# Pool carrier instructions ahead of the indirect DMAs in the expert phase

A Trainium2 kernel in raw Bass, reviewed for correctness before it was run.

## The reference

~~~python
import numpy as np
import jax
import jax.numpy as jnp
def _softmax(x, axis=-1):
    return jax.nn.softmax(x, axis=axis)
def _gelu(x):
    return jax.nn.gelu(x, approximate=True)
def _silu(x):
    return jax.nn.silu(x)
def _sigmoid(x):
    return jax.nn.sigmoid(x)
def _layernorm(x, axis=-1, eps=1e-05):
    m = jnp.mean(x, axis=axis, keepdims=True)
    v = jnp.var(x, axis=axis, keepdims=True)
    return (x - m) / jnp.sqrt(v + eps)
def _scatter_add(tgt, idx, src, axis=0):
    return tgt.at[idx].add(src)
def _segment_sum(src, seg, n):
    return jax.ops.segment_sum(src, seg, n)
kernel_name = 'mk_seq_preln_d1_jaxref_r4_9fee1b'
def setup_inputs(seed: int=0):
    np.random.seed(seed)
    _w = jnp.asarray
    def _L0_attn_setup():
        import jax, jax.numpy as jnp
        import numpy as np
        from jax import lax
        B, T, HID, NH = (4, 512, 256, 16)
        D = HID // NH
        LN_EPS = 1e-05
        NORM_EPS = 1e-06
        key = jax.random.key(seed)
        ks = jax.random.split(key, 3)
        s = 0.02
        return {'x': jax.random.normal(ks[0], (B, T, HID), jnp.float32), 'ln_g': jnp.ones((HID,), jnp.float32), 'ln_b': jnp.zeros((HID,), jnp.float32), 'w_qkvb': jax.random.normal(ks[1], (HID, 4 * HID), jnp.float32) * s, 'b_qkvb': jnp.zeros((4 * HID,), jnp.float32), 'w_out': jax.random.normal(ks[2], (HID, HID), jnp.float32) * s, 'b_out': jnp.zeros((HID,), jnp.float32)}
    _L0_attn_in = _L0_attn_setup()
    def _L0_ffn_setup():
        import jax, jax.numpy as jnp
        import numpy as np
        B, S, D = (1, 512, 256)
        E, K, F = (64, 8, 192)
        SF = 192
        C = 128
        ROUTED_SCALE = 1.0
        def _moe_forward(x, router_w, w_gate, w_up, w_down, ws_gate_up, ws_down):
            T = x.shape[0]
            logits = x.astype(jnp.float32) @ router_w.T
            probs = jax.nn.softmax(logits, axis=-1)
            topk_w, topk_ids = jax.lax.top_k(probs, K)
            topk_w = topk_w / jnp.sum(topk_w, axis=-1, keepdims=True)
            topk_w = topk_w.astype(x.dtype)
            N = T * K
            flat_e = topk_ids.reshape(-1)
            flat_w = topk_w.reshape(-1)
            tok = jnp.arange(N) // K
            onehot = flat_e[:, None] == jnp.arange(E)[None, :]
            pos = jnp.cumsum(onehot, axis=0)[jnp.arange(N), flat_e] - 1
            valid = pos < C
            idx = jnp.where(valid, flat_e * C + pos, E * C)
            x_buf = jnp.zeros((E * C + 1, x.shape[1]), x.dtype).at[idx].set(x[tok])
            xb = x_buf[:E * C].reshape(E, C, -1)
            g = jnp.einsum('ecd,edf->ecf', xb, w_gate)
            u = jnp.einsum('ecd,edf->ecf', xb, w_up)
            h = jax.nn.silu(g) * u
            y = jnp.einsum('ecf,efd->ecd', h, w_down).reshape(E * C, -1)
            safe = jnp.where(valid, idx, 0)
            contrib = y[safe] * (flat_w * valid.astype(flat_w.dtype))[:, None]
            routed = jax.ops.segment_sum(contrib, tok, num_segments=T)
            routed = routed * ROUTED_SCALE
            gu = x @ ws_gate_up
            sg, su = (gu[:, :SF], gu[:, SF:])
            shared = jax.nn.silu(sg) * su @ ws_down
            return routed + shared
        key = jax.random.key(seed)
        ks = jax.random.split(key, 7)
        w = 0.02
        return {'hidden_states': jax.random.normal(ks[0], (B, S, D), jnp.float32), 'router_w': jax.random.normal(ks[1], (E, D), jnp.float32) * w, 'w_gate': jax.random.normal(ks[2], (E, D, F), jnp.float32) * w, 'w_up': jax.random.normal(ks[3], (E, D, F), jnp.float32) * w, 'w_down': jax.random.normal(ks[4], (E, F, D), jnp.float32) * w, 'ws_gate_up': jax.random.normal(ks[5], (D, 2 * SF), jnp.float32) * w, 'ws_down': jax.random.normal(ks[6], (SF, D), jnp.float32) * w}
    _L0_ffn_in = _L0_ffn_setup()
    _d = {'L0_attn_x': _L0_attn_in['x'], 'L0_attn_ln_g': _L0_attn_in['ln_g'], 'L0_attn_ln_b': _L0_attn_in['ln_b'], 'L0_attn_w_qkvb': _L0_attn_in['w_qkvb'], 'L0_attn_b_qkvb': _L0_attn_in['b_qkvb'], 'L0_attn_w_out': _L0_attn_in['w_out'], 'L0_attn_b_out': _L0_attn_in['b_out'], 'L0_ffn_router_w': _L0_ffn_in['router_w'], 'L0_ffn_w_gate': _L0_ffn_in['w_gate'], 'L0_ffn_w_up': _L0_ffn_in['w_up'], 'L0_ffn_w_down': _L0_ffn_in['w_down'], 'L0_ffn_ws_gate_up': _L0_ffn_in['ws_gate_up'], 'L0_ffn_ws_down': _L0_ffn_in['ws_down']}
    _x0 = _d['L0_attn_x']
    _d['L0_attn_x'] = jax.random.normal(jax.random.fold_in(jax.random.key(seed), 1), (8, 1024, 256), dtype=_x0.dtype)
    del _x0
    return _d
def reference(L0_attn_x, L0_attn_ln_g, L0_attn_ln_b, L0_attn_w_qkvb, L0_attn_b_qkvb, L0_attn_w_out, L0_attn_b_out, L0_ffn_router_w, L0_ffn_w_gate, L0_ffn_w_up, L0_ffn_w_down, L0_ffn_ws_gate_up, L0_ffn_ws_down):
    def _L0_attn_ref(x, ln_g, ln_b, w_qkvb, b_qkvb, w_out, b_out):
        import jax, jax.numpy as jnp
        import numpy as np
        from jax import lax
        B, T, HID, NH = (4, 512, 256, 16)
        D = HID // NH
        LN_EPS = 1e-05
        NORM_EPS = 1e-06
        b, t = x.shape[:2]
        mu = jnp.mean(x, axis=-1, keepdims=True)
        var = jnp.mean((x - mu) ** 2, axis=-1, keepdims=True)
        normed = (x - mu) * lax.rsqrt(var + LN_EPS) * ln_g + ln_b
        proj = normed @ w_qkvb + b_qkvb
        q, k, v, beta_pre = jnp.split(proj, 4, axis=-1)
        beta = jax.nn.sigmoid(beta_pre)
        def heads(a):
            return a.reshape(b, t, NH, D).transpose(1, 0, 2, 3)
        q, k, v, beta = (heads(q), heads(k), heads(v), heads(beta))
        k = k / jnp.maximum(jnp.linalg.norm(k, axis=-1, keepdims=True), NORM_EPS)
        S0 = jnp.zeros((b, NH, D, D), x.dtype)
        def step(S, inp):
            q_t, k_t, v_t, beta_t = inp
            retrieval = jnp.einsum('bhij,bhj->bhi', S, k_t)
            S = S + jnp.einsum('bhi,bhj->bhij', beta_t * (v_t - retrieval), k_t)
            o_t = jnp.einsum('bhij,bhj->bhi', S, q_t)
            return (S, o_t)
        _, out_t = lax.scan(step, S0, (q, k, v, beta))
        scan_out = out_t.transpose(1, 0, 2, 3).reshape(b, t, NH * D)
        return x + scan_out @ w_out + b_out
    def _L0_ffn_ref(hidden_states, router_w, w_gate, w_up, w_down, ws_gate_up, ws_down):
        import jax, jax.numpy as jnp
        import numpy as np
        B, S, D = (1, 512, 256)
        E, K, F = (64, 8, 192)
        SF = 192
        C = 128
        ROUTED_SCALE = 1.0
        def _moe_forward(x, router_w, w_gate, w_up, w_down, ws_gate_up, ws_down):
            T = x.shape[0]
            logits = x.astype(jnp.float32) @ router_w.T
            probs = jax.nn.softmax(logits, axis=-1)
            topk_w, topk_ids = jax.lax.top_k(probs, K)
            topk_w = topk_w / jnp.sum(topk_w, axis=-1, keepdims=True)
            topk_w = topk_w.astype(x.dtype)
            N = T * K
            flat_e = topk_ids.reshape(-1)
            flat_w = topk_w.reshape(-1)
            tok = jnp.arange(N) // K
            onehot = flat_e[:, None] == jnp.arange(E)[None, :]
            pos = jnp.cumsum(onehot, axis=0)[jnp.arange(N), flat_e] - 1
            valid = pos < C
            idx = jnp.where(valid, flat_e * C + pos, E * C)
            x_buf = jnp.zeros((E * C + 1, x.shape[1]), x.dtype).at[idx].set(x[tok])
            xb = x_buf[:E * C].reshape(E, C, -1)
            g = jnp.einsum('ecd,edf->ecf', xb, w_gate)
            u = jnp.einsum('ecd,edf->ecf', xb, w_up)
            h = jax.nn.silu(g) * u
            y = jnp.einsum('ecf,efd->ecd', h, w_down).reshape(E * C, -1)
            safe = jnp.where(valid, idx, 0)
            contrib = y[safe] * (flat_w * valid.astype(flat_w.dtype))[:, None]
            routed = jax.ops.segment_sum(contrib, tok, num_segments=T)
            routed = routed * ROUTED_SCALE
            gu = x @ ws_gate_up
            sg, su = (gu[:, :SF], gu[:, SF:])
            shared = jax.nn.silu(sg) * su @ ws_down
            return routed + shared
        b, s, d = hidden_states.shape
        x = hidden_states.reshape(-1, d)
        out = _moe_forward(x, router_w, w_gate, w_up, w_down, ws_gate_up, ws_down)
        return out.reshape(b, s, d)
    x = L0_attn_x
    x = x + _L0_attn_ref(_layernorm(x, axis=-1), L0_attn_ln_g, L0_attn_ln_b, L0_attn_w_qkvb, L0_attn_b_qkvb, L0_attn_w_out, L0_attn_b_out)
    x = x + _L0_ffn_ref(_layernorm(x, axis=-1), L0_ffn_router_w, L0_ffn_w_gate, L0_ffn_w_up, L0_ffn_w_down, L0_ffn_ws_gate_up, L0_ffn_ws_down)
    return x
_drawn_inputs = setup_inputs
def setup_inputs(seed=0):
    import zlib
    import numpy as np
    out = dict(_drawn_inputs(seed))
    spreads = {'L0_attn_ln_g': (1.0, 0.6),
     'L0_attn_ln_b': (0.0, 0.8),
     'L0_attn_b_qkvb': (0.0, 0.318),
     'L0_attn_b_out': (0.0, 0.1)}
    factors = {'L0_ffn_router_w': 8.0,
     'L0_ffn_w_gate': 8.0,
     'L0_ffn_w_up': 8.0,
     'L0_ffn_w_down': 8.0,
     'L0_ffn_ws_gate_up': 7.707,
     'L0_ffn_ws_down': 7.739}
    for name, (base, spread) in spreads.items():
        noise = np.random.default_rng([zlib.crc32(name.encode()), seed]).standard_normal(out[name].shape)
        drawn = base * np.exp(spread * noise) if base else spread * noise
        out[name] = jnp.asarray(drawn.astype(out[name].dtype))
    for name, factor in factors.items():
        out[name] = (out[name] * factor).astype(out[name].dtype)
    return out
~~~

## The kernel before

This version passed the check below.

Parts that the change does not touch are left out, as marked.

~~~python
import concourse.bass as bass
from concourse import mybir
from contextlib import ExitStack
F32 = mybir.dt.float32
BF16 = mybir.dt.bfloat16
U32 = mybir.dt.uint32
ALU = mybir.AluOpType
ACT = mybir.ActivationFunctionType
AX = mybir.AxisListType
B, T, D = 8, 1024, 256
NH, HD = 16, 16
NT = B * T
P = 128
TILES = NT // P
BT = T // P
KC = D // P
GT = 4
GN = GT * P
GROUPS = TILES // GT
PROJ = 4 * D
PC = PROJ // P
E, TOPK, CAP, F = 64, 8, 128, 192
FH = F // 2
ROW = D + E
EPS, NORM_EPS = 1e-5, 1e-6
WIN = 128
NWIN = T // WIN
U = 16
HU = U // 2
# ... lines 30 to 38 left out
def build(nc, x, ln_g, ln_b, w_qkvb, b_qkvb, w_out, b_out, router_w, w_gate, w_up, w_down, ws_gate_up,
          ws_down, out):
    scratch = [nc.dram_tensor(n, s, F32, kind="Internal").ap() for n, s in (
# ... lines 42 to 44 left out
    with ExitStack() as keep:
        def sb(name, shape, dt=F32):
            return keep.enter_context(nc.sbuf_tensor(name, shape, dt))
# ... lines 48 to 62 left out
def row_moments(v, link, m):
    half = lambda i: m["stats"][:, :, i]
    link(v.tensor_tensor(m["mu"][:], half(1), half(4), ALU.add))
    link(v.tensor_tensor(m["tmp"][:], half(1), half(4), ALU.subtract))
    link(v.tensor_scalar(m["mu"][:], m["mu"][:], 0.5, None, ALU.mult))
    link(v.tensor_scalar(m["tmp"][:], m["tmp"][:], 0.5, None, ALU.mult))
    link(v.tensor_tensor(m["tmp"][:], m["tmp"][:], m["tmp"][:], ALU.mult))
    link(v.tensor_tensor(m["var"][:], half(2), half(5), ALU.add))
    link(v.scalar_tensor_tensor(m["var"][:], m["var"][:], 1.0 / D, m["tmp"][:], ALU.mult, ALU.add))
def moments(nc, m, x):
    with ExitStack() as c:
        x_in, stat, chain, need_sqrt, have_sqrt, id0 = (
            c.enter_context(nc.semaphore("mo_" + n)) for n in ("x_in", "stat", "chain", "need_sqrt", "have_sqrt", "id0"))
        eps = c.enter_context(nc.sbuf_tensor("mo_eps", [P, 1], F32))
# ... lines 77 to 83 left out
        def _(pool):
            pool.memset(m["ident"][:], 0.0).then_inc(id0, 1)
            pool.wait_ge(id0, 1)
            pool.affine_select(out=m["ident"][:], in_=m["ident"][:], compare_op=ALU.not_equal, fill=1.0,
                               base=0, pattern=[[-1, P]], channel_multiplier=1).then_inc(id0, 1)
        @block.scalar
        def _(act):
# ... lines 91 to 95 left out
        def _(v):
# ... lines 97 to 116 left out
            link(v.scalar_tensor_tensor(m["shift1"][:], m["mu"][:], -1.0, m["r1"][:], ALU.mult, ALU.mult))
            link(v.tensor_scalar(m["rs1"][:], m["r1"][:], 1.0, None, ALU.add))
def project(nc, m, ln_g, ln_b, w_qkvb, b_qkvb, lanes_dram):
    with ExitStack() as c:
        def sb(name, shape, dt=F32):
            return c.enter_context(nc.sbuf_tensor("pj_" + name, shape, dt))
        def sem(name):
            return c.enter_context(nc.semaphore("pj_" + name))
        W = sb("w_qkvb_sb", [P, KC, PROJ])
        bias, gain, off = sb("bias", [P, PC]), sb("gain", [P, KC]), sb("off", [P, KC])
        xh, nT, stage = sb("xh", [P, GT, D]), sb("nT", [P, 2, KC, GN]), sb("stage", [P, 2, PC, GN])
        tp = [c.enter_context(nc.psum_tensor(f"pj_tp{k}", [P, GN], F32)) for k in range(KC)]
        pj = [c.enter_context(nc.psum_tensor(f"pj_pj{k}", [P, GN], F32)) for k in range(4)]
# ... lines 130 to 132 left out
        LOADS = 4 * (KC + 2) + 2
# ... lines 134 to 157 left out
        def _(v):
            v.wait_ge(w_in, 16 * LOADS)
            with v.Fori(0, B) as b:
                for s in range(2):
                    v.wait_ge(tp_ready, b * 2 + s)
                    for r in range(GT):
                        n = b * BT + (s * GT + r)
                        v.tensor_scalar(xh[:, r, :], m["x"][:, bass.ds(n, 1), :].rearrange("p o d -> p (o d)"),
                                        m["r12"][:, bass.ds(n, 1)], m["shift"][:, bass.ds(n, 1)],
                                        ALU.mult, ALU.add).then_inc(xh_ready, 1)
                    v.wait_ge(stored[s], b * 16)
                    for k in range(4):
                        v.wait_ge(pj_ready, b * 16 + (8 * s + k + 1))
                        v.tensor_scalar(stage[:, s, k, :], pj[k][:], bias[:, k:k + 1], None,
                                        ALU.add).then_inc(dve_out, 1)
        @block.scalar
        def _(act):
# ... lines 175 to 208 left out
def scan(nc, m, lanes_dram, scan_dram):
    with ExitStack() as c:
        def sb(name, shape, dt=F32):
            return c.enter_context(nc.sbuf_tensor("sc_" + name, shape, dt))
        def sem(name):
            return c.enter_context(nc.semaphore("sc_" + name))
        lanes = sb("lanes", [P, 2, 4, HD, WIN])
        S = sb("S", [P, U, HD, HD])
        prod, outer = sb("prod", [P, HD, HD]), sb("outer", [P, HD, HD])
        ret, diff, u = sb("ret", [P, HD]), sb("diff", [P, HD]), sb("u", [P, HD])
        SQ = sb("SQ", [P, 2, HU, HD * HD])
        sq, norm = sb("sq", [P, HD, WIN]), sb("norm", [P, WIN])
        ow = sb("ow", [P, 2, HD, WIN])
        carrier = sb("carrier", [P, 3])
        red = [c.enter_context(nc.psum_tensor(f"sc_red{k}", [P, 512], F32)) for k in range(2)]
        step, sq_ready, ss_ready, norm_ready, prep, SQ_ready, SQ_used, ow_ready, beta_ready, carrier_set = map(sem, (
# ... lines 225 to 229 left out
        OPS = 6
# ... lines 231 to 283 left out
        def _(pool):
            pool.memset(carrier[:, 2:3], 0.0).then_inc(carrier_set, 1)
            pool.wait_ge(carrier_set, 1)
            pool.memset(SQ[:], 0.0).then_inc(SQ_ready, 2)
            pool.wait_ge(SQ_ready, 2)
            with pool.Fori(0, NWIN // 2) as p:
                for s in range(2):
                    w = p * 2 + s
                    pool.wait_ge(loaded[s], p * 16 + 16)
                    pool.tensor_tensor(carrier[:, 1:2], carrier[:, 2:3], carrier[:, 2:3], ALU.add)
                    with pool.Fori(0, WIN // U) as it:
                        for h in range(2):
# ... lines 296 to 304 left out
        def _(v):
            v.memset(S[:, U - 1], 0.0).then_inc(step, 1)
            with v.Fori(0, NWIN // 2) as p:
                for s in range(2):
                    w = p * 2 + s
                    K = lanes[:, s, k_]
                    v.wait_ge(sq_ready, w + 1)
                    v.tensor_reduce(norm[:], sq[:].rearrange("p j t -> p t j"), AX.X, ALU.add).then_inc(ss_ready, 1)
                    v.wait_ge(norm_ready, w + 1)
                    v.tensor_scalar(norm[:], norm[:], NORM_EPS, None, ALU.max).then_inc(prep, 1)
# ... lines 315 to 319 left out
                    v.wait_ge(beta_ready, w + 1)
                    v.memset(carrier[:, 0:1], 0.0)
                    with v.Fori(0, WIN // U) as it:
                        for i in range(U):
# ... lines 324 to 329 left out
                            v.wait_ge(step, n + 1)
                            v.tensor_reduce(ret[:], prod[:], AX.X, ALU.add).then_inc(step, 1)
                            v.wait_ge(step, n + 2)
                            v.tensor_tensor(diff[:], lanes[:, s, v_, :, at].rearrange("p i o -> p (i o)"), ret[:],
# ... lines 334 to 341 left out
                            if i % HU == 0:
                                v.wait_ge(SQ_ready, w * 16 + it * 2 + (1 + i // HU))
                            v.tensor_tensor(new, old, outer[:], ALU.add).then_inc(step, 1)
def attn_out(nc, m, scan_dram, w_out, b_out):
    with ExitStack() as c:
        def sb(name, shape, dt=F32):
            return c.enter_context(nc.sbuf_tensor("ao_" + name, shape, dt))
        def sem(name):
            return c.enter_context(nc.semaphore("ao_" + name))
        W, brow, ones = sb("w_out_sb", [P, KC, D]), sb("brow", [1, D]), sb("ones", [1, P])
        oT, eps = sb("oT", [P, 2, KC, GN]), sb("eps", [P, 1])
        ps = [c.enter_context(nc.psum_tensor(f"ao_ps{k}", [P, 512], F32)) for k in range(4)]
# ... lines 354 to 391 left out
        def _(v):
# ... lines 393 to 395 left out
            with v.Fori(0, B) as b:
                for r in range(BT):
# ... lines 398 to 400 left out
                    v.wait_ge(y_ready, n + 1)
                    v.tensor_tensor(xt, xt, ps[r % GT][:, 0:D], ALU.add).then_inc(chain, 1)
                    v.wait_ge(chain, n + 1)
                    v.bn_stats(m["stats"][:, bass.ds(n, 1), :].rearrange("p o s -> p (o s)"), xt).then_inc(stat, 1)
# ... lines 405 to 411 left out
def route(nc, m, router_w, ws_gate_up, ws_down, rows_dram, counts_dram, ends_dram, out):
    with ExitStack() as c:
        def sb(name, shape, dt=F32):
            return c.enter_context(nc.sbuf_tensor("rt_" + name, shape, dt))
        def sem(name):
            return c.enter_context(nc.semaphore("rt_" + name))
        RW, RT = sb("router_rows", [E, D]), sb("router_T", [P, KC, E])
        GU, DN = sb("shared_gu", [P, KC, 2 * F]), sb("shared_dn", [FH, 2, D])
# ... lines 420 to 423 left out
        cnt, tot = sb("cnt", [E, 2, GT, P]), sb("tot", [E, TILES])
        wsum, carrier = sb("wsum", [P, GT]), sb("carrier", [P, 1])
        th, act_in = sb("th", [FH, 2, GN]), sb("act_in", [FH, 2, GN])
        zero, onesE = sb("zero", [P, ROW]), sb("onesE", [E, TILES])
        tp = [c.enter_context(nc.psum_tensor(f"rt_tp{k}", [P, GN], F32)) for k in range(KC)]
        lg = c.enter_context(nc.psum_tensor("rt_lg", [P, GT, P], F32))
        cp = c.enter_context(nc.psum_tensor("rt_cp", [E, 2, 512], F32))
        gu = [c.enter_context(nc.psum_tensor(f"rt_gu{k}", [P, GN], F32)) for k in range(3)]
        names = ("w_in consts h_ready tp_ready hT_ready lg_ready mx ex_ready topk mask_ready cp_ready cnt_ready "
                 "gate_ready up_ready th_ready t_done a_done dn_ready x_done chain tail_sem id0 rt0 group_chain").split()
        q = {n: sem(n) for n in names}
        rows_out, cnt_out, base_out = ([sem(f"{n}{s}") for s in range(2)] for n in ("rows_out", "cnt_out", "base_out"))
# ... lines 436 to 447 left out
                    g = b * 2 + s
                    sp.wait_ge(q["mask_ready"], g + 1)
                    sp.dma_start(rows_dram.rearrange("(n p) f -> p n f", p=P)[:, bass.ds(g * GT, GT), :],
                                 rows[:, s]).then_inc(rows_out[s], 16)
                    sp.wait_ge(q["cnt_ready"], g + 1)
                    sp.dma_start(counts_dram.rearrange("(e n) t -> e n t", e=E)[:, bass.ds(g * GT, GT), :],
                                 cnt[:, s]).then_inc(cnt_out[s], 16)
                    sp.wait_ge(q["x_done"], g * GT + GT)
                    sp.dma_start(out.rearrange("(n p) f -> p n f", p=P)[:, bass.ds(g * GT, GT), :],
                                 m["x"][:, bass.ds(g * GT, GT), :]).then_inc(base_out[s], 16)
            sp.wait_ge(q["chain"], 1)
            sp.dma_start(ends_dram.rearrange("o (e n) -> (o e) n", e=E), tot[:]).then_inc(q["tail_sem"], 16)
            sp.wait_ge(q["tail_sem"], 48)
            for s in range(2):
                for x in (rows_out, cnt_out, base_out):
                    sp.wait_ge(x[s], 16 * B)
        @block.gpsimd
        def _(pool):
            pool.memset(zero[:], 0.0).then_inc(q["consts"], 1)
            pool.memset(onesE[:], 1.0).then_inc(q["consts"], 1)
            pool.memset(trif[:], 2.0).then_inc(q["id0"], 1)
            pool.wait_ge(q["id0"], 1)
            pool.affine_select(out=trif[:, 0:P], in_=trif[:, 0:P], compare_op=ALU.is_ge, fill=0.0, base=0,
                               pattern=[[1, P]], channel_multiplier=-1).then_inc(q["id0"], 1)
            pool.wait_ge(q["id0"], 2)
            pool.tensor_tensor(trif[:, 0:P], trif[:, 0:P], m["ident"][:], ALU.subtract).then_inc(q["id0"], 1)
            pool.wait_ge(q["id0"], 3)
            pool.tensor_copy(tri[:], trif[:]).then_inc(q["consts"], 1)
        @block.tensor
        def _(pe):
            pe.wait_ge(q["w_in"], 48)
            for k in range(KC):
                last = pe.transpose(tp[k][:, 0:E], RW[:, k * P:(k + 1) * P], m["ident"][0:E, 0:E])
            last.then_inc(q["rt0"], 1)
            pe.wait_ge(q["rt0"], 3)
            pe.wait_ge(q["consts"], 3)
            with pe.Fori(0, B) as b:
                for s in range(2):
                    g = b * 2 + s
                    pe.wait_ge(q["hT_ready"], g * 2)
                    pe.wait_ge(q["h_ready"], g * GT + GT)
                    for r in range(GT):
                        for k in range(KC):
                            last = pe.transpose(tp[k][:, r * P:(r + 1) * P], rows[:, s, r, k * P:(k + 1) * P],
                                                m["ident"][:])
                    last.then_inc(q["tp_ready"], 1)
                    pe.wait_ge(q["hT_ready"], g * 2 + 2)
                    pe.wait_ge(q["ex_ready"], g * GT)
                    for r in range(GT):
                        for k in range(KC):
                            last = pe.matmul(lg[:, r, 0:E], hT[:, s, k, r * P:(r + 1) * P], RT[:, k, :],
                                             start=k == 0, stop=k == KC - 1)
                    last.then_inc(q["lg_ready"], 1)
                    for f in range(2):
                        pe.wait_ge(q["t_done"], g * 2 + f)
                        for j in range(KC):
                            last = pe.matmul(gu[0][0:FH, :], GU[:, j, f * FH:(f + 1) * FH], hT[:, s, j, :],
                                             start=j == 0, stop=j == KC - 1)
                        last.then_inc(q["gate_ready"], 1)
                        pe.wait_ge(q["a_done"], g * 2 + f)
                        for j in range(KC):
                            last = pe.matmul(gu[1][0:FH, :], GU[:, j, F + f * FH:F + (f + 1) * FH], hT[:, s, j, :],
                                             start=j == 0, stop=j == KC - 1)
                        last.then_inc(q["up_ready"], 1)
                    pe.wait_ge(q["mask_ready"], g + 1)
                    pe.wait_ge(q["cnt_ready"], g)
                    for r in range(GT):
                        last = pe.matmul(cp[:, r // 2, (r % 2) * 256:(r % 2) * 256 + P + 1], mask[:, r, :], tri[:],
                                         start=True, stop=True)
                    last.then_inc(q["cp_ready"], 1)
                    pe.wait_ge(q["a_done"], g * 2 + 2)
                    for r in range(GT):
                        h = r % 2
                        pe.wait_ge(q["x_done"], g * GT + r)
                        for f in range(2):
                            last = pe.matmul(gu[2][:, 0:D], act_in[:, f, r * P:(r + 1) * P], DN[:, f, :],
                                             start=f == 0, stop=f == 1)
                        last.then_inc(q["dn_ready"], 1)
        @block.scalar
        def _(act):
            act.wait_ge(q["rt0"], 1)
            for k in range(KC):
                act.copy(RT[:, k, :], tp[k][:, 0:E]).then_inc(q["rt0"], 1)
            with act.Fori(0, B) as b:
                for s in range(2):
                    g = b * 2 + s
                    act.wait_ge(rows_out[s], b * 16)
                    for r in range(GT):
                        n = b * BT + (s * GT + r)
                        act.activation(rows[:, s, r, 0:D], m["x"][:, bass.ds(n, 1), :].rearrange("p o d -> p (o d)"),
                                       ACT.Identity, bias=m["shift1"][:, bass.ds(n, 1)], scale=m["r1"][:, bass.ds(n, 1)]
                                       ).then_inc(q["h_ready"], 1)
                    act.wait_ge(q["tp_ready"], g + 1)
                    for k in range(KC):
                        act.copy(hT[:, s, k, :], tp[k][:]).then_inc(q["hT_ready"], 1)
                    for r in range(GT):
                        act.wait_ge(q["mx"], g * GT + GT)
                        act.activation(ex[:, r, :], lg[:, r, 0:E], ACT.Exp, bias=neg[:, r:r + 1]
                                       ).then_inc(q["ex_ready"], 1)
                    for f in range(2):
                        act.wait_ge(q["gate_ready"], g * 2 + (f + 1))
                        act.wait_ge(q["t_done"], g * 2)
                        act.activation(th[:, f, :], gu[0][0:FH, :], ACT.Tanh, scale=0.5).then_inc(q["th_ready"], 1)
                    act.wait_ge(q["cp_ready"], g + 1)
                    act.wait_ge(cnt_out[s], b * 16)
                    act.copy(tot[:, bass.ds(g * GT, GT)].rearrange("e (a r) -> e a r", r=2),
                             cp[:].rearrange("e a (r t) -> e a r t", r=2)[:, :, :, P]).then_inc(q["topk"], 1)
                    act.copy(cnt[:, s].rearrange("e (a r) t -> e a r t", r=2),
                             cp[:].rearrange("e a (r t) -> e a r t", r=2)[:, :, :, 0:P]).then_inc(q["cnt_ready"], 1)
        @block.vector
        def _(v):
            L = 9
            cs = q["group_chain"]
            with v.Fori(0, B) as b:
                for s in range(2):
                    g = b * 2 + s
                    link2 = Chain(v, cs, g * L)
                    v.wait_ge(q["lg_ready"], g + 1)
                    v.memset(carrier[:], 0.0)
                    for r in range(GT):
                        last = v.max(m8[:, r, :], lg[:, r, 0:E])
                    link2(last)
                    v.wait_ge(q["ex_ready"], g * GT)
                    link2(v.tensor_scalar(neg[:], m8[:, :, 0], -1.0, None, ALU.mult))
                    v.nop().then_inc(q["mx"], GT)
                    v.wait_ge(q["ex_ready"], g * GT + GT)
                    v.memset(carrier[:], 0.0)
                    for r in range(GT):
                        last = v.max(e8[:, r, :], ex[:, r, :])
                    link2(last)
                    link2(v.tensor_reduce(wsum[:], e8[:], AX.X, ALU.add))
                    link2(v.reciprocal(wsum[:], wsum[:]))
                    v.memset(carrier[:], 0.0)
                    for r in range(GT):
                        last = v.match_replace(rep[:, r, :], e8[:, r, :], ex[:, r, :], -1.0)
                    link2(last)
                    v.wait_ge(q["cp_ready"], g)
                    link2(v.tensor_scalar(mask[:], rep[:], 0.0, None, ALU.is_lt))
                    link2(v.tensor_tensor(ex[:], ex[:], mask[:], ALU.mult))
                    link2(v.tensor_tensor(rows[:, s, :, D:ROW], ex[:],
                                          wsum[:].rearrange("p (r o) -> p r o", o=1).broadcast_to([P, GT, E]), ALU.mult))
                    v.nop().then_inc(q["mask_ready"], 1)
                    for f in range(2):
                        v.wait_ge(q["th_ready"], g * 2 + (f + 1))
                        v.scalar_tensor_tensor(th[:, f, :], th[:, f, :], 1.0, gu[0][0:FH, :], ALU.add, ALU.mult
                                               ).then_inc(q["t_done"], 1)
                        v.wait_ge(q["t_done"], g * 2 + (f + 1))
                        v.wait_ge(q["up_ready"], g * 2 + (f + 1))
                        v.wait_ge(q["dn_ready"], g * GT)
                        v.scalar_tensor_tensor(act_in[:, f, :], th[:, f, :], 0.5, gu[1][0:FH, :], ALU.mult, ALU.mult
                                               ).then_inc(q["a_done"], 1)
                    for r in range(GT):
                        n = b * BT + (s * GT + r)
                        xt = m["x"][:, bass.ds(n, 1), :].rearrange("p o d -> p (o d)")
                        v.wait_ge(q["dn_ready"], n + 1)
                        v.tensor_tensor(xt, xt, gu[2][:, 0:D], ALU.add).then_inc(q["x_done"], 1)
            v.wait_ge(q["topk"], groups)
            v.wait_ge(q["consts"], 2)
            v.tensor_scalar(tot[:], tot[:], 0.5, None, ALU.mult).then_inc(cs, 1)
            v.wait_ge(cs, groups * L + 1)
            v.tensor_tensor_scan(tot[:], onesE[:], tot[:], 0.0, ALU.mult, ALU.add).then_inc(q["chain"], 1)
def experts(nc, w_gate, w_up, w_down, rows_dram, counts_dram, ends_dram, out):
    R = 4
    with ExitStack() as c:
        def sb(name, shape, dt=F32):
            return c.enter_context(nc.sbuf_tensor("ex_" + name, shape, dt))
        def sem(name):
            return c.enter_context(nc.semaphore("ex_" + name))
        ident = sb("ident2", [P, P])
        ends, le = sb("ends", [P, E, TILES]), sb("le", [P, E, TILES])
        slot, tok = sb("slot", [P, 1]), sb("tok", [P, P])
        tile_of, first, none, goal = sb("tile_of", [P, E]), sb("first", [P, E]), sb("none", [P, E]), sb("goal", [P, E])
        row_f, base = sb("row_f", [P, E]), sb("base", [P, E])
        row_id, tok_id = sb("row_id", [P, E], U32), sb("tok_id", [P, E], U32)
        eoff = sb("eoff", [P, E])
        row_cur, tok_cur = sb("row_cur", [P, R], U32), sb("tok_cur", [P, R], U32)
        vr, junk, pos = sb("vr", [P, R, P]), sb("junk", [P, R, P]), sb("pos", [P, R])
        WGU, WD = sb("wgu", [P, R, 2, KC, F]), sb("wd", [FH, R, 2, D])
        xg, xT = sb("xg", [P, R, ROW]), sb("xT", [P, 2, KC, P])
        th, t2, aT, yw = sb("th", [FH, 2, 2, P]), sb("t2", [FH, 2, 2, P]), sb("aT", [FH, 2, 2, P]), sb("yw", [P, R, D])
        tp = [c.enter_context(nc.psum_tensor(f"ex_tp{k}", [P, 512], F32)) for k in range(2)]
        gu = [c.enter_context(nc.psum_tensor(f"ex_gu{k}", [P, 4, P], F32)) for k in range(2)]
        yp = [c.enter_context(nc.psum_tensor(f"ex_yp{k}", [P, 512], F32)) for k in range(2)]
        names = ("ends_in consts chain ids row_copied pos_done pos_copied tok_copied tp_ready xT_ready gu_ready "
                 "th_ready t2_ready a_ready y_ready yw_ready id0").split()
        q = {n: sem(n) for n in names}
        w_in, v_in, x_in, added = ([sem(f"{n}{s}") for s in range(R)] for n in ("w_in", "v_in", "x_in", "added"))
        block = c.enter_context(nc.Block())
        @block.sync
        def _(sp):
            sp.dma_start(ends[:].rearrange("p e n -> p (e n)"), ends_dram.broadcast_to([P, E * TILES])).then_inc(q["ends_in"], 16)
            with sp.Fori(0, E // R) as it:
                for s in range(R):
                    e = it * R + s
                    sp.wait_ge(q["y_ready"], it * R)
                    for g, w in enumerate((w_gate, w_up)):
                        sp.dma_start(WGU[:, s, g], w[bass.ds(e, 1)].rearrange("o (k p) f -> p (o k) f", p=P)
                                     ).then_inc(w_in[s], 16)
                    sp.dma_start(WD[:, s], w_down[bass.ds(e, 1)].rearrange("o (k p) f -> p (o k) f", p=FH)
                                 ).then_inc(w_in[s], 16)
        @block.gpsimd
        def _(pool):
            pool.memset(ident[:], 0.0).then_inc(q["id0"], 1)
            pool.wait_ge(q["id0"], 1)
            pool.affine_select(out=ident[:], in_=ident[:], compare_op=ALU.not_equal, fill=1.0,
                               base=0, pattern=[[-1, P]], channel_multiplier=1).then_inc(q["consts"], 1)
            pool.iota(slot[:], pattern=[[0, 1]], base=0, channel_multiplier=1,
                      allow_small_or_imprecise_dtypes=True).then_inc(q["consts"], 1)
            pool.iota(tok[:], pattern=[[1, P]], base=0, channel_multiplier=0,
                      allow_small_or_imprecise_dtypes=True).then_inc(q["consts"], 1)
            pool.iota(eoff[:], pattern=[[TILES, E]], base=0, channel_multiplier=0,
                      allow_small_or_imprecise_dtypes=True).then_inc(q["consts"], 1)
            with pool.Fori(0, E // R) as it:
                for s in range(R):
                    pool.wait_ge(q["row_copied"], it * R + (s + 1))
                    pool.wait_ge(q["pos_done"], it * R)
                    pool.indirect_dma_start(
                        out=vr[:, s], out_offset=None, in_=counts_dram,
                        in_offset=bass.IndirectOffsetOnAxis(ap=row_cur[:, s:s + 1], axis=0),
                        bounds_check=E * TILES - 1).then_inc(v_in[s], 16)
            with pool.Fori(0, E // R) as it:
                for s in range(R):
                    pool.wait_ge(q["tok_copied"], it * R + (s + 1))
                    pool.wait_ge(q["yw_ready"], it * R)
                    pool.indirect_dma_start(
                        out=xg[:, s], out_offset=None, in_=rows_dram,
                        in_offset=bass.IndirectOffsetOnAxis(ap=tok_cur[:, s:s + 1], axis=0),
                        bounds_check=NT + P - 1).then_inc(x_in[s], 16)
                for s in range(R):
                    pool.wait_ge(q["yw_ready"], it * R + (s + 1))
                    if s:
                        pool.wait_ge(added[s - 1], it * 16 + 16)
                    else:
                        pool.wait_ge(added[R - 1], it * 16)
                    pool.indirect_dma_start(
                        out=out, out_offset=bass.IndirectOffsetOnAxis(ap=tok_cur[:, s:s + 1], axis=0),
                        in_=yw[:, s], in_offset=None, bounds_check=NT + P - 1, compute_op=ALU.add
                    ).then_inc(added[s], 16)
            pool.wait_ge(added[R - 1], 16 * (E // R))
        @block.tensor
        def _(pe):
            pe.wait_ge(q["consts"], 1)
            with pe.Fori(0, E // R) as it:
                for s in range(R):
                    d = s % 2
                    e = it * R + s
                    pe.wait_ge(x_in[s], it * 16 + 16)
                    if s >= 2:
                        pe.wait_ge(q["xT_ready"], e - 1)
                    else:
                        pe.wait_ge(q["xT_ready"], it * R)
                    for k in range(KC):
                        last = pe.transpose(tp[d][:, k * P:(k + 1) * P], xg[:, s, k * P:(k + 1) * P], ident[:])
                    last.then_inc(q["tp_ready"], 1)
                    pe.wait_ge(w_in[s], it * 48 + 48)
                    pe.wait_ge(q["xT_ready"], e + 1)
                    pe.wait_ge(q["a_ready"], e - 1 if s >= 2 else it * R)
                    for g in range(2):
                        for f in range(2):
                            for k in range(KC):
                                last = pe.matmul(gu[d][0:FH, g * 2 + f, :], WGU[:, s, g, k, f * FH:(f + 1) * FH],
                                                 xT[:, d, k, :], start=k == 0, stop=k == KC - 1)
                    last.then_inc(q["gu_ready"], 1)
                    pe.wait_ge(q["a_ready"], e + 1)
                    pe.wait_ge(q["yw_ready"], e - 1 if s >= 2 else it * R)
                    for f in range(2):
                        last = pe.matmul(yp[d][:, 0:D], aT[:, d, f, :], WD[:, s, f, :], start=f == 0, stop=f == 1)
                    last.then_inc(q["y_ready"], 1)
        @block.scalar
        def _(act):
            with act.Fori(0, E // R) as it:
                for s in range(R):
                    d = s % 2
                    e = it * R + s
                    act.wait_ge(q["tp_ready"], e + 1)
                    act.wait_ge(q["gu_ready"], e - 1 if s >= 2 else it * R)
                    act.copy(xT[:, d].rearrange("p k t -> p (k t)"), tp[d][:, 0:KC * P]).then_inc(q["xT_ready"], 1)
                    act.wait_ge(q["gu_ready"], e + 1)
                    act.wait_ge(q["t2_ready"], e - 1 if s >= 2 else it * R)
                    act.activation(th[:, d], gu[d][0:FH, 0:2, :], ACT.Tanh, scale=0.5).then_inc(q["th_ready"], 1)
                    act.wait_ge(q["y_ready"], e + 1)
                    act.wait_ge(added[s], it * 16)
                    act.activation(yw[:, s], yp[d][:, 0:D], ACT.Copy, scale=xg[:, s, bass.ds(e + D, 1)]
                                   ).then_inc(q["yw_ready"], 1)
        @block.vector
        def _(v):
            link = Chain(v, q["chain"])
            v.wait_ge(q["ends_in"], 16)
            v.wait_ge(q["consts"], 4)
            sc = slot[:, 0:1]
            link(v.tensor_scalar(le[:], ends[:], sc, None, ALU.is_le))
            link(v.tensor_reduce(tile_of[:], le[:], AX.X, ALU.add))
            link(v.tensor_tensor(le[:], le[:], ends[:], ALU.mult))
            link(v.tensor_reduce(first[:], le[:], AX.X, ALU.max))
            link(v.tensor_scalar(none[:], tile_of[:], float(TILES), None, ALU.is_ge))
            link(v.tensor_scalar(goal[:], first[:], sc, -2.0, ALU.subtract, ALU.mult))
            link(v.tensor_scalar(goal[:], goal[:], 1.0, None, ALU.add))
            link(v.scalar_tensor_tensor(goal[:], none[:], -4.0 * NT, goal[:], ALU.mult, ALU.add))
            link(v.tensor_scalar(row_f[:], tile_of[:], float(TILES - 1), None, ALU.min))
            link(v.tensor_tensor(row_f[:], row_f[:], eoff[:], ALU.add))
            link(v.tensor_copy(row_id[:], row_f[:]))
            link(v.tensor_scalar(base[:], none[:], sc, None, ALU.mult))
            link(v.scalar_tensor_tensor(base[:], tile_of[:], float(P), base[:], ALU.mult, ALU.add))
            with v.Fori(0, E // R) as it:
                for s in range(R):
                    v.wait_ge(v_in[s], it * 16)
                    v.tensor_copy(row_cur[:, s:s + 1], row_id[:, bass.ds(it * R + s, 1)]).then_inc(q["row_copied"], 1)
                for s in range(R):
                    v.wait_ge(v_in[s], it * 16 + 16)
                    v.scalar_tensor_tensor(junk[:, s], vr[:, s], goal[:, bass.ds(it * R + s, 1)], tok[:], ALU.is_equal,
                                           ALU.mult, accum_out=pos[:, s:s + 1]).then_inc(q["pos_done"], 1)
                    v.wait_ge(q["pos_done"], it * R + (s + 1))
                    v.tensor_tensor(tok_id[:, bass.ds(it * R + s, 1)], pos[:, s:s + 1], base[:, bass.ds(it * R + s, 1)],
                                    ALU.add).then_inc(q["ids"], 1)
            v.wait_ge(q["ids"], E)
            with v.Fori(0, E // R) as it:
                for s in range(R):
                    v.wait_ge(added[s], it * 16)
                    v.tensor_copy(tok_cur[:, s:s + 1], tok_id[:, bass.ds(it * R + s, 1)]).then_inc(q["tok_copied"], 1)
                for s in range(R):
                    d = s % 2
                    e = it * R + s
                    v.wait_ge(q["th_ready"], e + 1)
                    v.scalar_tensor_tensor(t2[:, d], th[:, d], 1.0, gu[d][0:FH, 0:2, :], ALU.add, ALU.mult
                                           ).then_inc(q["t2_ready"], 1)
                    v.wait_ge(q["t2_ready"], e + 1)
                    v.wait_ge(q["y_ready"], e - 1 if s >= 2 else it * R)
                    v.scalar_tensor_tensor(aT[:, d], t2[:, d], 0.5, gu[d][0:FH, 2:4, :], ALU.mult, ALU.mult
                                           ).then_inc(q["a_ready"], 1)
_INS = ['L0_attn_x', 'L0_attn_ln_g', 'L0_attn_ln_b', 'L0_attn_w_qkvb', 'L0_attn_b_qkvb', 'L0_attn_w_out',
        'L0_attn_b_out', 'L0_ffn_router_w', 'L0_ffn_w_gate', 'L0_ffn_w_up', 'L0_ffn_w_down',
        'L0_ffn_ws_gate_up', 'L0_ffn_ws_down']
def kernel(**inputs):
    import numpy as _np
    import concourse.bacc as _bacc
    from concourse import mybir as _mybir
    from concourse.bass_utils import run_bass_kernel_spmd as _run
    nc = _bacc.Bacc("TRN2", target_bir_lowering=False, num_devices=1)
    arrays, args = {}, []
    for name in _INS:
        a = _np.ascontiguousarray(inputs[name])
        arrays[f"in_{name}_dram"] = a
        args.append(nc.dram_tensor(f"in_{name}_dram", a.shape, _mybir.dt.from_np(a.dtype), kind="ExternalInput").ap())
    args.append(nc.dram_tensor("out_0_dram", (NT + P, D), F32, kind="ExternalOutput").ap())
    build(nc, *args)
    r = _run(nc, [arrays], core_ids=[0])
    return r.results[0]["out_0_dram"][0:NT].reshape(B, T, D)
~~~

## The change

The change gives the Pool engine in `experts` a small arithmetic instruction, `carry()`, between the semaphore waits and each indirect DMA, so that an ordinary engine instruction takes the waits, as `scan` and `route` already do with their own carriers. A two-column tile holds a zero source and a throwaway destination. The tile is cleared once at the start, and the `id0` wait is raised to cover that clear as well as the clear of the identity. The data path of the expert phase is meant to stay the same.

~~~diff
--- before.py
+++ after.py
@@ -614,8 +614,9 @@
         def sem(name):
             return c.enter_context(nc.semaphore("ex_" + name))
         ident = sb("ident2", [P, P])
         ends, le = sb("ends", [P, E, TILES]), sb("le", [P, E, TILES])
+        carrier = sb("carrier", [P, 2])
         slot, tok = sb("slot", [P, 1]), sb("tok", [P, P])
         tile_of, first, none, goal = sb("tile_of", [P, E]), sb("first", [P, E]), sb("none", [P, E]), sb("goal", [P, E])
         row_f, base = sb("row_f", [P, E]), sb("base", [P, E])
         row_id, tok_id = sb("row_id", [P, E], U32), sb("tok_id", [P, E], U32)
@@ -646,10 +647,13 @@
                     sp.dma_start(WD[:, s], w_down[bass.ds(e, 1)].rearrange("o (k p) f -> p (o k) f", p=FH)
                                  ).then_inc(w_in[s], 16)
         @block.gpsimd
         def _(pool):
+            def carry():
+                pool.tensor_tensor(carrier[:, 0:1], carrier[:, 1:2], carrier[:, 1:2], ALU.add)
+            pool.memset(carrier[:], 0.0).then_inc(q["id0"], 1)
             pool.memset(ident[:], 0.0).then_inc(q["id0"], 1)
-            pool.wait_ge(q["id0"], 1)
+            pool.wait_ge(q["id0"], 2)
             pool.affine_select(out=ident[:], in_=ident[:], compare_op=ALU.not_equal, fill=1.0,
                                base=0, pattern=[[-1, P]], channel_multiplier=1).then_inc(q["consts"], 1)
             pool.iota(slot[:], pattern=[[0, 1]], base=0, channel_multiplier=1,
                       allow_small_or_imprecise_dtypes=True).then_inc(q["consts"], 1)
@@ -660,16 +664,18 @@
             with pool.Fori(0, E // R) as it:
                 for s in range(R):
                     pool.wait_ge(q["row_copied"], it * R + (s + 1))
                     pool.wait_ge(q["pos_done"], it * R)
+                    carry()
                     pool.indirect_dma_start(
                         out=vr[:, s], out_offset=None, in_=counts_dram,
                         in_offset=bass.IndirectOffsetOnAxis(ap=row_cur[:, s:s + 1], axis=0),
                         bounds_check=E * TILES - 1).then_inc(v_in[s], 16)
             with pool.Fori(0, E // R) as it:
                 for s in range(R):
                     pool.wait_ge(q["tok_copied"], it * R + (s + 1))
                     pool.wait_ge(q["yw_ready"], it * R)
+                    carry()
                     pool.indirect_dma_start(
                         out=xg[:, s], out_offset=None, in_=rows_dram,
                         in_offset=bass.IndirectOffsetOnAxis(ap=tok_cur[:, s:s + 1], axis=0),
                         bounds_check=NT + P - 1).then_inc(x_in[s], 16)
@@ -678,8 +684,9 @@
                     if s:
                         pool.wait_ge(added[s - 1], it * 16 + 16)
                     else:
                         pool.wait_ge(added[R - 1], it * 16)
+                    carry()
                     pool.indirect_dma_start(
                         out=out, out_offset=bass.IndirectOffsetOnAxis(ap=tok_cur[:, s:s + 1], axis=0),
                         in_=yw[:, s], in_offset=None, bounds_check=NT + P - 1, compute_op=ALU.add
                     ).then_inc(added[s], 16)
~~~

## The check

The check is the build for the chip, then a run in the instruction-level simulator with its race detector on. The run must end, and the outputs must be finite and agree with the reference within bounds. The ways it can end:

A. it passes
B. a data race: two accesses to the same memory (SBUF, PSUM or DRAM) that nothing orders, a PSUM bank conflict among them
C. a semaphore race: a wait that different increments can meet, or an increment or clear that is not ordered with a wait and can change what the wait sees
D. deadlock or hang: instructions wait on each other for ever, whether the build finds the cycle, the simulator stops, or the run times out
E. NaN or inf turns up in an output or on the way
F. wrong values: finite, but they differ from the reference by more than the check allows
G. a read of memory that was never written or still holds another tile's data, or an access out of bounds
H. the build refuses the kernel: no space, an operand or instruction that the hardware rules do not allow, or a check of the builder such as low-precision accumulation
I. the chip stops the program with an error

## The review, before the run

**`carrier[:, 0:1]`: least trust.** Every `carry()` runs `pool.tensor_tensor(carrier[:, 0:1], carrier[:, 1:2], carrier[:, 1:2], ALU.add)`. It writes the same 128 words each time, carries no `.then_inc`, and nothing reads the result.

Trip `it = 0` of the first Pool loop:
- The waits are `row_copied >= 1, 2, 3, 4` and `pos_done >= 0`.
- Vector supplies all four `row_copied` increments without Pool, because its own waits are `v_in[s] >= 0`.
- Carry 0, DMA 0 and carry 1 are therefore separated by no wait that depends on carry 0 having completed. Two writes to the same bytes are ordered only by Pool program order.
- The gather half of the second loop repeats this. `tok_copied` 1 to 4 in trip 0 come from Vector waiting on `added[s] >= 0`, and `yw_ready >= 0` is free.

In the scatter half, `added[s - 1] >= it * 16 + 16` does depend on an earlier Pool DMA. That DMA's completion signals the DMA, not the carrier.

The older carriers never met this case:
- In `route`, a chained instruction and a wait separate the `v.memset(carrier[:], 0.0)` calls.
- In `scan`, the Pool carrier runs once per window, and the Pool work of the window, with its `SQ_ready` handshake, lies between.
- `scan` also has Pool wait on itself after `pool.memset(SQ[:], 0.0).then_inc(SQ_ready, 2)`, before the loop that follows. That suggests the author orders even overwrites on one engine.

On silicon the repeated write looks harmless. The Trainium skill's GPSIMD Engine Reference says each core works through its own partitions in turn, and all these writes cover the same partitions with the same zero. The open question is whether the detector accepts engine order for write-after-write. The visible code has no passing Pool or Vector pair that settles it.

**Waits and DMAs.** If the last wait is attached to the carrier, the indirect DMA after it must still start behind the carrier. Both are in Pool's stream and descriptor generation runs on the Pool cores, so order should hold. If the DMA could pass the carrier, `vr`, `xg` and the accumulating writes to `out` would race, which is the same class of failure.

**Carrier initialisation: safe.** `pool.memset(carrier[:], 0.0)` writes both columns. Its `id0` increment and the one from `ident` total 2, and `pool.wait_ge(q["id0"], 2)` needs both. Column 1 is never written again, so the source reads are ordered and finite.

**`id0`: safe.** In `experts`, only Pool increments it and only Pool waits on it. The total is 2 against a wait of 2.

**Other counts: unchanged.**
- `row_copied`, `pos_done`, `tok_copied` and `yw_ready` each gain 4 per trip, 64 over 16 trips.
- `v_in[s]`, `x_in[s]` and `added[s]` each gain 16 per trip.
- `carry()` increments nothing, so no threshold shifts.

**Deadlock: closed.** No new wait depends on a later instruction. The carrier needs only waits that already stood before the DMA.

**Buffers `vr`, `xg`, `yw`, `row_cur`, `tok_cur`: unchanged.** The waits and their order are as before. The carrier touches none of these tiles.

**Space and legality: safe.** The tile adds 8 bytes of payload per partition. `ends` and `le` take 32 KiB, the expert weights 20 KiB and the rest about 24 KiB. Operands are fp32 in SBUF, start at partition 0 and have shape `[P, 1]`. The same instruction form already passes in `scan`. The name becomes `ex_carrier`, distinct from the `sc_` and `rt_` names.

**Numerics: unchanged.** Column 0 is `0 + 0` and reaches no output.

Only the unsynchronised overwrite of column 0 stays open. A destination column per slot would not fully close it, since slots recur. An increment on the carrier with a Pool wait before the next one would.

Chances: A 0.41, B 0.49, C 0.02, D 0.02, E 0.005, F 0.02, G 0.01, H 0.02, I 0.005.

Forecast: B

## The result

The version failed with a data race.

~~~text
RaceCondition: Single-core race (core 0)
WRITE(ex_carrier) without proper synchronization with prior op WRITE(ex_carrier) which is Pool instruction #1058, but this WRITE is only synchronized with Pool instructions through #1057.
Prior Instruction I-3876 :  PL TensorTensor wait:S[ex_pos_done]>=R[Pool_tmp_3870] out=[dt.float32@ex_carrier_set:[[2, 128], [1, 1]]] in=[dt.float32@ex_carrier_set+1:[[2, 128], [1, 1]], dt.float32@ex_carrier_set+1:[[2, 128], [1, 1]]] op=AluOpType.add 
Current Instruction I-3884 :  PL TensorTensor wait:S[ex_pos_done]>=R[Pool_tmp_3870] out=[dt.float32@ex_carrier_set:[[2, 128], [1, 1]]] in=[dt.float32@ex_carrier_set+1:[[2, 128], [1, 1]], dt.float32@ex_carrier_set+1:[[2, 128], [1, 1]]] op=AluOpType.add 
~~~

## The repair

A later version passed the same check. Against the failing version:

~~~diff
--- before.py
+++ after.py
@@ -609,19 +609,18 @@
 def experts(nc, w_gate, w_up, w_down, rows_dram, counts_dram, ends_dram, out):
     R = 4
     with ExitStack() as c:
         def sb(name, shape, dt=F32):
             return c.enter_context(nc.sbuf_tensor("ex_" + name, shape, dt))
         def sem(name):
             return c.enter_context(nc.semaphore("ex_" + name))
         ident = sb("ident2", [P, P])
         ends, le = sb("ends", [P, E, TILES]), sb("le", [P, E, TILES])
-        carrier = sb("carrier", [P, 2])
         slot, tok = sb("slot", [P, 1]), sb("tok", [P, P])
         tile_of, first, none, goal = sb("tile_of", [P, E]), sb("first", [P, E]), sb("none", [P, E]), sb("goal", [P, E])
         row_f, base = sb("row_f", [P, E]), sb("base", [P, E])
         row_id, tok_id = sb("row_id", [P, E], U32), sb("tok_id", [P, E], U32)
         eoff = sb("eoff", [P, E])
         row_cur, tok_cur = sb("row_cur", [P, R], U32), sb("tok_cur", [P, R], U32)
         vr, junk, pos = sb("vr", [P, R, P]), sb("junk", [P, R, P]), sb("pos", [P, R])
         WGU, WD = sb("wgu", [P, R, 2, KC, F]), sb("wd", [FH, R, 2, D])
         xg, xT = sb("xg", [P, R, ROW]), sb("xT", [P, 2, KC, P])
@@ -643,22 +642,23 @@
                     sp.wait_ge(q["y_ready"], it * R)
                     for g, w in enumerate((w_gate, w_up)):
                         sp.dma_start(WGU[:, s, g], w[bass.ds(e, 1)].rearrange("o (k p) f -> p (o k) f", p=P)
                                      ).then_inc(w_in[s], 16)
                     sp.dma_start(WD[:, s], w_down[bass.ds(e, 1)].rearrange("o (k p) f -> p (o k) f", p=FH)
                                  ).then_inc(w_in[s], 16)
         @block.gpsimd
         def _(pool):
             def carry():
-                pool.tensor_tensor(carrier[:, 0:1], carrier[:, 1:2], carrier[:, 1:2], ALU.add)
-            pool.memset(carrier[:], 0.0).then_inc(q["id0"], 1)
+                pool.reg_add(count, count, 1)
+            count = pool.alloc_register("carrier")
+            pool.reg_mov(count, 0)
             pool.memset(ident[:], 0.0).then_inc(q["id0"], 1)
-            pool.wait_ge(q["id0"], 2)
+            pool.wait_ge(q["id0"], 1)
             pool.affine_select(out=ident[:], in_=ident[:], compare_op=ALU.not_equal, fill=1.0,
                                base=0, pattern=[[-1, P]], channel_multiplier=1).then_inc(q["consts"], 1)
             pool.iota(slot[:], pattern=[[0, 1]], base=0, channel_multiplier=1,
                       allow_small_or_imprecise_dtypes=True).then_inc(q["consts"], 1)
             pool.iota(tok[:], pattern=[[1, P]], base=0, channel_multiplier=0,
                       allow_small_or_imprecise_dtypes=True).then_inc(q["consts"], 1)
             pool.iota(eoff[:], pattern=[[TILES, E]], base=0, channel_multiplier=0,
                       allow_small_or_imprecise_dtypes=True).then_inc(q["consts"], 1)
             with pool.Fori(0, E // R) as it:
~~~

## Which parts matter

Each of these was run through the same check:

- only the part of the repair at lines 652 to 655 (from `pool.tensor_tensor(carrier[:, 0:1], carrier[:, 1:2], carrier[:, 1:2], `) of the failing version: passed the check

## Why

**The fault.** `carry()` issues `pool.tensor_tensor(carrier[:, 0:1], carrier[:, 1:2], carrier[:, 1:2], ALU.add)`. Every call writes the same column. The instruction has no `.then_inc`, trip 0 of the first Pool loop has no wait between two calls that depends on it having completed, and the next call writes the same bytes.

**Order of events in trip 0 of the first Pool loop.**
- For slot `s`, Pool waits on `row_copied >= s + 1` and `pos_done >= 0`.
- Vector raises `row_copied` after `v.wait_ge(v_in[s], it * 16)`, which is a wait for 0. All four increments can arrive with no Pool instruction of this loop complete.
- The carry for `s = 0` and the carry for `s = 1` therefore have only Pool's program order between them.
- Vector did first pass `v.wait_ge(q["consts"], 4)`, whose last increments come from Pool's three `iota` instructions. Its increments vouch for Pool up to there and for nothing later.

**The message.** Both instructions are Pool TensorTensors that write `ex_carrier` and wait on `S[ex_pos_done]>=R[Pool_tmp_3870]`. Of the two Pool loops, only the first waits on `pos_done`. Its threshold `it * R` is the same for all four slots, which fits the shared register.

The earlier write is Pool #1058, and the later one is covered only through #1057. That gap of one fits a write that nothing vouches for. The numbers cannot be counted out to a slot or trip, because earlier phases are partly left out. The detector thus does not accept Pool program order for this write after write.

The gather half of the second loop has the same shape in trip 0, with `tok_copied` and `yw_ready >= 0`. The message reports only one pair, so no run shows whether that half was reported too.

**The repair.** The carrier becomes `pool.reg_add(count, count, 1)`, with `pool.alloc_register` and `pool.reg_mov(count, 0)` to set it up. It writes a Pool register, so no shared memory is overwritten. This removes the race and does not merely hide it. The increment carries no data, and `count` is not read anywhere else in the lines shown.

The part at lines 652 to 655 passed on its own. It holds four things:
- the new `carry()` body;
- the register setup;
- the removal of the carrier's `memset`;
- the return of the `id0` wait from 2 to 1.

The last two belong together: without that `memset` only `ident` increments `id0`, so a wait for 2 would never be met. No run separates these lines. By the message, the `carry()` body is what cures the fault, since both instructions named are the TensorTensor.

Deleting `carrier = sb("carrier", [P, 2])` has nothing to do with it. The part passed with that tile still allocated.

**Not settled.** The version before the change passed with no carrier in `experts`, so no run shows that this check needs one there. Where the waits attach once the carrier is a register operation is also not shown. Keeping the memory carrier, with an increment on it and a Pool wait before the next call, should also order the writes (not run).

## On a chip

Probably only the checker objects. By the Trainium skill's GPSIMD Engine Reference, each core serves the same 16 partitions of every instruction and starts the next one after finishing its share, and the hazard it describes is a read of partitions that another core wrote. By the code, both writes store 0.0 to the same words and nothing reads them; no chip run is shown.

## The review in hindsight

The review was right in both letter and place. The deciding step was tracing trip 0 with real thresholds: "Carry 0, DMA 0 and carry 1 are therefore separated by no wait that depends on carry 0 having completed." The message names two such writes, in the loop that waits on `pos_done`.

It also asked why the older carriers pass. Chained instructions and waits separate the `route` memsets, and a `SQ_ready` handshake lies within each `scan` window. That kept a familiar pattern from standing as proof.

The chance of 0.41 left on a pass came from one open question, "whether the detector accepts engine order for write-after-write". The code shown has no passing Pool or Vector pair that answers it, so the doubt was fair. The nearest hints leaned weakly towards a race. Pool waits on `SQ_ready` after its own `memset`, and Vector waits on its own `pos_done` before it can reach the same slot of `junk` again, though the next instruction's read of `pos` needs that second wait in any case.

Its remedy, an increment and a Pool wait, is sound by the same reasoning but was not run. The repair took another way and dropped the memory write.

## What to carry to other kernels

When a dummy instruction is added to take a wait, treat its destination as a real buffer. If the instruction is issued again, find the wait that depends on the previous write having completed, starting with the first trip, where thresholds of 0 order nothing. The run shows that program order on Pool does not satisfy this detector for two writes to the same bytes. A carrier that touches only a register passed.
